# A change to a kernel

A Trainium2 kernel in raw Bass. Each change is traced through the code before it is run; then its result is given, and at the end why.

## The inputs

From the reference program:

~~~python
kernel_name = 'mk_prb_d1_jaxref_r4_85c1eb'
~~~

The reference program's inputs, by name, type and shape:

~~~text
L0_attn_x: float32 [4, 512, 512]
L0_attn_w_in: float32 [512, 2320]
L0_attn_conv_w: float32 [1280, 4]
L0_attn_conv_b: float32 [1280]
L0_attn_dt_bias: float32 [16]
L0_attn_A_log: float32 [16]
L0_attn_D: float32 [16]
L0_attn_norm_w: float32 [1024]
L0_attn_w_out: float32 [1024, 512]
L0_ffn_W1: float32 [2048, 512]
L0_ffn_W2: float32 [512, 2048]
L0_ffn_W3: float32 [2048, 512]
~~~

## The kernel

This version passes the check below. Parts that the changes do not touch are left out, as marked.

~~~python
import numpy as np
import concourse.bass as bass
from concourse import mybir
from contextlib import ExitStack
FP32, FP16, BF16, I32 = mybir.dt.float32, mybir.dt.float16, mybir.dt.bfloat16, mybir.dt.int32
ALU, ACT, AX = mybir.AluOpType, mybir.ActivationFunctionType, mybir.AxisListType
P = 128
NB, L, D = 4, 512, 512
KD = D // P
E, NH, HD, NS = 1024, 16, 64, 128
QE = E // P
CONV = E + 2 * NS
MC, MZ = CONV // P, E // P
TAPS = 4
NC = L // P
HF = 2048
JF = HF // P
# ... lines 18 to 20 left out
NT = MC + MZ + 2 * JF
PARTS, W2R = 5, 4
AHEAD = 3
FREE_BANK = 3
DT = 2 * E + 2 * NS
B_TILE, C_TILE = QE, QE + 1
CONV_ORDER = [B_TILE, C_TILE] + list(range(QE))
G0 = 4
N_FRONT = MC + MZ
G1_PIECES = ((4, 8), (8, 12), (12, 16), (16, 18))
RING = (("1", 0), ("3", 0), ("1", 1), ("3", 1), ("1", 2), ("3", 2), ("1", 3), ("3", 3))
NRING = 5
RING_AT = {key: n for n, key in enumerate(RING)}
# ... lines 34 to 45 stand in the diff
    "S": (6, 12, 20, 27),
    "R": (8, 16, 24, 35),
    "E": (None, 6, 14, 22),
    "Y": (6, 14, 22, 32),
    "N": (8, 16, 24, 34),
    "Q": (8, 16, 24, 34),
    "V": (10, 18, 26, 36),
    "W": (12, 20, 28, 38),
}
PREP_AT = {"LN": 35, "XT": 40, "DT": 41, "SUM": 48}
# ... lines 56 to 62 stand in the diff
def make_schedule(b):
    tiles = [(k, j) for j in range(JF) for k in "AU"] + [("G", j) for j in range(JF)]
# ... lines 65 to 69 left out
    else:
        for f in FRONT:
            if f == "P":
                seq += tiles[n:n + 2]
                n += 2
            else:
# ... lines 76 to 88 stand in the diff
        seq.append(item)
    return seq + tiles[n:] + [("OUT", 0)]
WEIGHTS, EVICTED = ("C", "Z", "A", "U"), ("C", "Z", "A", "U", "H")
SCHEDULES = [make_schedule(b) for b in range(NB)]
STREAMS = [[key for key in s if key[0] in WEIGHTS] for s in SCHEDULES]
POS = [{key: n for n, key in enumerate(s)} for s in STREAMS]
# ... lines 95 to 105 left out
def make_tanhs(b):
    stream, keys = STREAMS[b], []
    for n, key in enumerate(stream):
        keys += [key] * (key[0] in "ZA") + [stream[n - 1]] * (n > 0 and stream[n - 1][0] == "C")
    return keys
TANH_KEYS = [make_tanhs(b) for b in range(NB)]
# ... lines 112 to 117 stand in the diff
    def at(self, nb, i):
        assert nb * self.per_batch + self.start + i >= 0
        return nb * self.per_batch + (self.start + i + 1)
class Steps:
    def __init__(self, sem):
        self.sem, self.n = sem, 0
    def step(self, ins):
        ins.then_inc(self.sem, 1)
        self.n += 1
        return self.n
def build(nc, x, w_in, w_dt, w1, w3, w2, w_out, conv_w, conv_b, dt_bias, a_log, d_cols, norm_w, consts, out):
# ... lines 129 to 134 left out
    with ctx:
        def sb(name, shape, dt=FP32):
            return ctx.enter_context(nc.sbuf_tensor(name, shape, dt))
        def sem(name):
            return ctx.enter_context(nc.semaphore(name))
        con = sb("con", [P, 4 * P])
        ident, tri_le, tri_gt, ones = (con[:, i * P:(i + 1) * P] for i in range(4))
# ... lines 142 to 148 left out
        dtb, nega, dcol, nw = sb("dtb", [P, NH]), sb("nega", [P, NH]), sb("dcol", [P, QE]), sb("nw", [P, QE])
        IN0, IN1, W13, WO, W2 = range(5)
        scl, inv, total = sb("scl", [P, 5]), sb("inv", [P, 5]), sb("total", [P, 5])
        half = sb("half", [P, 5])
        row_sq = sb("row_sq", [P, 40])
        SQ_G0, SQ_G1, SQ_WO, SQ_13, SQ_W2 = 0, 4, 9, 18, 23
        nws = sb("nws", [P, QE])
# ... lines 156 to 162 stand in the diff
            a = arena[:, used[0]:used[0] + words]
            used[0] += words
            return a if dt == FP32 else a.bitcast(dt)
        def cut(v, n):
            return v.rearrange("p (a b) -> p a b", a=n)
        def at(start, words):
            return arena[:, start:start + words]
        hid_at = used[0]
        hid_hi, hid_lo = cut(view(JF * L // 2, FP16), JF), cut(view(JF * L // 2, FP16), JF)
        XT = cut(view(MC * L), MC)
        gz = cut(view(MZ * L), MZ)
        csbc_at = used[0]
        csbc, Eb = cut(view(NH * P), NH), cut(view(NH * P), NH)
        Xdt_at = used[0]
        Xdt, Xdec, ecsb, state, t1, XD, y = (view(E) for _ in range(7))
        Bs, Gm = view(P), view(P)
# ... lines 179 to 185 stand in the diff
        raw_at = used[0]
        raw = [cut(view(KD * P), KD) for _ in range(2)]
        parts = [view(KD * P, FP16) for _ in range(PARTS)]
        part_hi = [cut(v[:, 0:KD * P], KD) for v in parts]
        part_lo = [cut(v[:, KD * P:2 * KD * P], KD) for v in parts]
# ... lines 191 to 193 left out
        hs_at = used[0]
# ... lines 195 to 198 left out
        xraw = cut(view(NC * D), NC)
        racc_at = used[0]
        racc = cut(view(NC * D), NC)
        xr_at = used[0]
# ... lines 203 to 209 left out
        rstd, nmr, rp1, nmr_cur, rp1_cur = (view(NC) for _ in range(5))
        assert used[0] <= arena_words
        TILE = KD * P
        CHUNK = 4 * TILE
        staged = at(hid_at, 2 * G0 * TILE + 8 * TILE).rearrange("p (n c) -> p n c", c=TILE)
        ring = [at(csbc_at, CHUNK), at(csbc_at + CHUNK, CHUNK)] + [at(Xdt_at + k * CHUNK, CHUNK) for k in range(3)]
        spare_at = Xdt_at + 3 * CHUNK
# ... lines 217 to 225 stand in the diff
        wo_junk = at(yl_at, D // 2).bitcast(BF16)
        raws = [raw[0], raw[1]] + [cut(at(w2s_at + s * D, D), KD) for s in range(W2R)]
        def front_raw(p):
            return raw[p] if p < 2 else staged[:, p - 2, :].rearrange("p (k m) -> p k m", k=KD)
        def raw_tile(p):
            return front_raw(p) if p < N_FRONT else raws[(p - N_FRONT) % RAWS]
        ps = ctx.enter_context(nc.psum_tensor("ps", [P, 8 * L], FP32))
        def bank(i, n=1):
# ... lines 234 to 240 stand in the diff
        d_mid = [sem(f"d_mid{i}") for i in range(2)]
# ... lines 242 to 244 left out
        d_wst = [sem(f"d_wst{i}") for i in range(PARTS)]
        d_parts = [sem(f"d_parts{i}") for i in range(PARTS)]
# ... lines 247 to 249 left out
        sq_g0, sq_g1, sq_w2, sq_wo = sem("sq_g0"), sem("sq_g1"), sem("sq_w2"), sem("sq_wo")
        guards = sem("guards")
        sum_g0, sum_g1, sum_w2, sum_wo = sem("sum_g0"), sem("sum_g1"), sem("sum_w2"), sem("sum_wo")
# ... lines 253 to 259 stand in the diff
        signals = []
# ... lines 261 to 263 left out
        w_hi = signal("w_hi", NT)
        w_lo = signal("w_lo", NT)
# ... lines 266 to 269 left out
        xt_done = signal("xt_done", MC, 1)
# ... lines 271 to 286 left out
        xd_ok = signal("xd_ok", NC)
# ... lines 288 to 297 left out
        diag_read = signal("diag_read", NC, 1)
# ... lines 299 to 305 left out
        mamba_evac = signal("mamba_evac", NC, 1)
        ln_ok = signal("ln_ok", 1)
        xn_ok = signal("xn_ok", NC)
        pe_xt = signal("pe_xt", NC)
        xh_ok = signal("xh_ok", NC)
        xl_ok = signal("xl_ok", NC)
# ... lines 312 to 329 left out
        def group(p):
            return IN0 if p < G0 else IN1 if p < N_FRONT else W13
# ... lines 332 to 336 left out
        def load_raw(sp, p):
            q = p - N_FRONT
            if q >= RAWS:
                sp.wait_ge(w_lo.sem, w_lo.at(0, p - RAWS))
            elif q < 2:
# ... lines 342 to 350 stand in the diff
            sp.dma_start(h_raw[j % W2R], w2_mid[:, j, :]).then_inc(d_h[j % W2R], 16)
        def store_parts(sp, p):
            sp.wait_ge(w_lo.sem, w_lo.at(0, p))
            sp.dma_start(w_parts[POS[1][STREAMS[0][p]]], parts[p % PARTS]).then_inc(d_wst[p % PARTS], 16)
        def load_parts(sp, g):
            sp.wait_ge(tile_done.sem, tile_done.at(0, g - PARTS))
# ... lines 357 to 364 left out
        def load_ring(sp, n):
# ... lines 366 to 373 left out
            sp.dma_start(ring[n % NRING].rearrange("p (n c) -> p n c", n=4),
                         src[4 * k:4 * k + 4].rearrange("n p c -> p n c")).then_inc(d_ring[n % NRING], 16)
        @block.sync
        def _(sp):
# ... lines 378 to 380 left out
            sp.sem_inc(d_out, 1)
# ... lines 382 to 403 stand in the diff
                        if NT <= g < NB * NT:
                            load_parts(sp, g)
                    if kind == "K":
                        for n in range(NRING + 2 * i, min(NRING + 2 * i + 2, len(RING))):
                            load_ring(sp, n)
                    elif kind == "F":
                        sp.wait_ge(f_out_ok, i + 1)
                        sp.dma_start(w2_mid[i * 8:(i + 1) * 8].rearrange("a j d -> (a j) d"), w2m[i % 2]).then_inc(d_mid[i % 2], 16)
                    elif kind == "HL":
                        sp.wait_ge(esub_ok.sem, esub_ok.at(0, NC - 1))
                        for s in range(2):
                            sp.wait_ge(d_mid[s], 16 * (JF // 2))
                        for j in range(W2R):
                            load_h(sp, j)
                    elif kind == "H":
                        if i + W2R < JF:
                            load_h(sp, i + W2R)
                        sp.wait_ge(evac.sem, evicted(0, (kind, i)))
# ... lines 422 to 427 stand in the diff
                            sp.wait_ge(wo_l, QE)
                        sp.wait_ge(pe_xt.sem, pe_xt.at(b, NC - 1))
                        sp.dma_start(xraw, x[b + 1].rearrange("(t p) d -> p t d", p=P)).then_inc(d_xraw, 16)
                    elif kind == "U" and i >= JF - W2R and b > 0:
                        if b == 1 and i == JF - W2R:
                            for s in range(W2R):
                                sp.wait_ge(d_w2st[s], 16 * (JF // W2R))
# ... lines 435 to 441 left out
            sp.wait_ge(d_out, NB * NC * 16 + 1)
        def three(out_ap, lhs, rhs, n):
            for i in range(n):
                for s, (a, c) in enumerate(((0, 0), (0, 1), (1, 0))):
                    ins = nc.tensor.matmul(out_ap, lhs(i, a), rhs(i, c), start=(i == 0 and s == 0),
# ... lines 447 to 458 stand in the diff
        def pe_dt_proj(pe, nb):
            if nb == 0:
                pe.wait_ge(wdt_l, 1)
            pe.wait_ge(xl_ok.sem, xl_ok.at(nb, NC - 1))
            xs, ws = (xh, xl), (wdt_hi, wdt_lo)
            for t in range(NC):
                ins = three(bank(6)[:, t * NH:(t + 1) * NH], lambda k, a: xs[a][:, k, t * P:(t + 1) * P],
                            lambda k, c: ws[c][:, k, :], KD)
            ins.then_inc(pe_dt.sem, 1)
        def pe_cumsums(pe, nb):
# ... lines 469 to 472 left out
            for t in range(NC):
                ins = nc.tensor.matmul(bank(6)[0:NH, t * P:(t + 1) * P], av[:, t * NH:(t + 1) * NH], tri_le,
# ... lines 475 to 479 left out
        def _(pe):
# ... lines 481 to 487 left out
            for b in range(NB):
# ... lines 489 to 500 left out
                            pe.wait_ge(evac.sem, evicted(0, ("H", JF - 1)))
# ... lines 502 to 513 left out
                for kind, i in SCHEDULES[b]:
# ... lines 515 to 518 left out
                    elif kind == "G1S":
                        pe.wait_ge(scale_g0, 1)
                        pe.wait_ge(sq_g1, len(G1_PIECES))
                        pe_norm(pe, SQ_G1, SQ_G1 + 5, sum_g1)
                    elif kind == "K":
                        pe.wait_ge(scale_g1, 1)
                        pe.wait_ge(ones16_ok, 1)
                        if i > 0:
                            pe.wait_ge(k_read, i)
# ... lines 528 to 550 stand in the diff
                            pe.wait_ge(scale_w2, 1)
                        else:
                            pe.wait_ge(evac.sem, evicted(0, ("H", i - 1)))
                        pe.wait_ge(d_h[i % W2R], 16 * (i // W2R + 1))
                        nc.tensor.matmul(bank(4), had_b, h_raw[i % W2R], start=True, stop=True).then_inc(h_done, 1)
                    elif kind == "WOS":
                        pe.wait_ge(k_read, KC)
                        pe.wait_ge(sq_wo, QE)
                        pe_norm(pe, SQ_WO, SQ_WO + 9, sum_wo)
                    elif kind == "T":
# ... lines 561 to 570 left out
                        for q in range(QE):
                            ins = nc.tensor.transpose(bank(4, 2)[:, q * P:(q + 1) * P], XT[:, q, cols], ident)
# ... lines 573 to 576 left out
                    elif kind == "S":
                        pe.wait_ge(bs_ok.sem, bs_ok.at(b, c))
                        pe.wait_ge(gm_ok.sem, gm_ok.at(b, c))
                        if c > 0:
# ... lines 581 to 584 left out
                            for q in range(QE):
                                ins = nc.tensor.matmul(bank(6, 2)[:, q * P:(q + 1) * P], state[:, q * P:(q + 1) * P],
# ... lines 587 to 593 left out
                    elif kind == "Y":
# ... lines 595 to 597 left out
                        for h in range(NH):
                            r, q = HD * (h % 2), h // 2
                            ins = nc.tensor.matmul(bank(6, 2)[r:r + HD, q * P:(q + 1) * P], Xdt[:, h * HD:(h + 1) * HD],
# ... lines 601 to 621 left out
                    elif kind == "G":
                        pe.wait_ge(hid_l.sem, hid_l.at(b, i))
                        if b == 0:
                            pe.wait_ge(evac.sem, evicted(0, ("H", i)))
# ... lines 626 to 628 left out
                        for t in (0, FREE_BANK, 1, 2):
                            if i == 0 and t == FREE_BANK:
                                pe.wait_ge(mamba_evac.sem, mamba_evac.at(b, NC - 2))
                            elif i == 0:
                                pe.wait_ge(evac.sem, evicted(b, STREAMS[b][NT - 1]))
                            for s, (a, d) in enumerate(((0, 0), (0, 1), (1, 0))):
                                ins = nc.tensor.matmul(bank(t), hw[a][:, i, t * P:(t + 1) * P], w2s[i % W2R][:, d, :],
                                                       start=(i == 0 and s == 0), stop=(i == JF - 1 and s == 2),
                                                       skip_group_check=True)
# ... lines 638 to 643 stand in the diff
                    elif kind == "SUM":
                        pe_cumsums(pe, i)
        def act_xn(act, nb):
            act.wait_ge(ln_ok.sem, ln_ok.at(nb, 0))
# ... lines 648 to 655 stand in the diff
        def act_dt(act, steps, nb):
# ... lines 657 to 659 left out
            nc.scalar.activation(de, de, ACT.Exp, scale=-1.0).then_inc(dt_exp.sem, 1)
            act.wait_ge(dt_u.sem, dt_u.at(nb, 0))
            nc.scalar.activation(dl, du, ACT.Ln).then_inc(dt_ln.sem, 1)
        def act_sums(act, steps, nb):
# ... lines 664 to 670 left out
            nc.scalar.activation(csT, bank(6)[0:NH, :], ACT.Copy).then_inc(cst_ok.sem, 1)
            nc.scalar.activation(ecsT, bank(6)[0:NH, :], ACT.Exp).then_inc(ecst_ok.sem, 1)
# ... lines 673 to 676 left out
        @block.scalar
# ... lines 678 to 683 stand in the diff
            def square(junk, w, column, done):
# ... lines 685 to 697 stand in the diff
                else:
                    act.wait_ge(d_raw[(p - N_FRONT) % RAWS], ((p - N_FRONT) // RAWS + 1) * 16)
                    act.wait_ge(scale_13, 1)
                act.wait_ge(tile_done.sem, tile_done.at(0, p - PARTS))
                if p >= PARTS:
# ... lines 703 to 709 stand in the diff
            nc.scalar.activation(nega[:], nega[:], ACT.Exp).then_inc(alog_e, 1)
# ... lines 711 to 717 stand in the diff
                    if n < 2:
                        if b > 0:
                            act.wait_ge(evac.sem, evicted(b - 1, STREAMS[b - 1][NT - 1]))
                        return tb[n % 2]
                    kind, i = TANH_KEYS[b][n - 2]
                    if kind == "C":
                        act.wait_ge(xt_done.sem, xt_done.at(b, C_ORDER[i]))
# ... lines 725 to 727 left out
                def finish(key):
                    kind, i = key
                    p = POS[b][key]
                    src = tile_bank(b, key)
                    if kind == "C":
# ... lines 733 to 738 stand in the diff
                                             bias=cb[:, i:i + 1]).then_inc(acc_ok.sem, 1)
                    elif kind in "ZA":
                        slot = tanh_slot(key)
                        act.wait_ge(tile_done.sem, tile_done.at(b, p))
                        nc.scalar.activation(slot, src, ACT.Tanh, scale=(f_half if kind == "Z" else f_13)[:, 0:1]).then_inc(tanh_ok.sem, 1)
                    else:
# ... lines 745 to 747 left out
                        nc.scalar.activation(hid_hi[:, i, :], hs[i % 2], ACT.Copy).then_inc(hid_h.sem, 1)
# ... lines 749 to 752 left out
                        nc.scalar.activation(slot, acc[C_ORDER[last[1]] % 2], ACT.Tanh).then_inc(tanh_ok.sem, 1)
# ... lines 754 to 787 stand in the diff
                        act.wait_ge(scale_w2, 1)
                        if i < W2R:
                            act.wait_ge(w_lo.sem, w_lo.at(0, NT - 1))
# ... lines 791 to 793 left out
                        nc.scalar.activation(w2s[i % W2R][:, 0, :], bank(4), ACT.Copy, scale=f_had[:, 0:1]).then_inc(had_hi, 1)
# ... lines 795 to 818 left out
                    elif kind == "T":
                        if b == 0 and c == 0:
                            act.wait_ge(k_sums, KC)
                        act.wait_ge(mamba_evac.sem, mamba_evac.at(b, max(c - 2, -1)))
# ... lines 823 to 833 stand in the diff
                    elif kind == "S":
                        if c == 0:
                            act.wait_ge(pe_state.sem, pe_state.at(b, 0))
                            nc.scalar.activation(state, bank(4, 2), ACT.Copy).then_inc(state0_ok.sem, 1)
                    elif kind == "Y":
                        act.wait_ge(ygate_ok.sem, ygate_ok.at(b, c))
                        nc.scalar.activation(t1, y, ACT.Square, accum_out=ssum).then_inc(sq_ok.sem, 1)
# ... lines 841 to 883 left out
        def dve_xl(dve, nb, quarters=range(NC)):
            for t in quarters:
                dve.wait_ge(xh_ok.sem, xh_ok.at(nb, t))
                nc.vector.scalar_tensor_tensor(out=xl[:, :, t * P:(t + 1) * P], in0=xt_bank(nb, t).rearrange("p (k n) -> p k n", k=KD),
                                               scalar=XS, in1=xh[:, :, t * P:(t + 1) * P], op0=ALU.mult,
                                               op1=ALU.subtract).then_inc(xl_ok.sem, 1)
# ... lines 890 to 911 left out
        def _(dve):
            steps = Steps(dve_steps)
            nc.vector.memset(row_sq[:], 2.0 ** -60).then_inc(guards, 1)
            def to_scale(n, sums, op):
                v, h = total[:, n:n + 1], half[:, n:n + 1]
                k = steps.step(nc.vector.tensor_reduce(out=v, in_=sums, axis=AX.X, op=op))
                dve.wait_ge(steps.sem, k)
                k = steps.step(nc.vector.tensor_scalar(h.bitcast(I32), v.bitcast(I32), 1, 0x3F800000, ALU.logical_shift_right,
                                                       ALU.bitwise_and))
                dve.wait_ge(steps.sem, k)
                steps.step(nc.vector.tensor_scalar(scl[:, n:n + 1].bitcast(I32), h.bitcast(I32), -1, 204 << 23, ALU.mult, ALU.add))
                k = steps.step(nc.vector.tensor_scalar(inv[:, n:n + 1].bitcast(I32), h.bitcast(I32), 1, 50 << 23, ALU.mult, ALU.add))
# ... lines 924 to 936 stand in the diff
            dve.wait_ge(d_par, 16 * N_PAR)
            steps.step(nc.vector.tensor_scalar(cw[:, B_TILE:, :], cw[:, B_TILE:, :], f_half0[:, 0:1], None, ALU.mult))
            steps.step(nc.vector.tensor_scalar(cw[:, 0:2, :], cw[:, 0:2, :], f_half0[:, 0:1], None, ALU.mult))
# ... lines 940 to 953 stand in the diff
            dve.wait_ge(d_con, 16)
            steps.step(nc.vector.tensor_scalar(cmean[:], ones[:, 0:1], 1.0 / E, None, ALU.mult))
            nc.vector.tensor_copy(ones16, ones).then_inc(ones16_ok, 1)
            dve.wait_ge(alog_e, 1)
            steps.step(nc.vector.tensor_scalar(nega[:], nega[:], -1.0, None, ALU.mult))
            for b in range(NB):
# ... lines 960 to 965 left out
                def finish(key):
# ... lines 967 to 970 left out
                    if kind == "C":
# ... lines 972 to 978 left out
                        for s in range(1, TAPS):
                            ins = nc.vector.scalar_tensor_tensor(out=a[:, s:L], in0=src[:, 0:L - s],
# ... lines 981 to 1003 left out
                steps.step(nc.vector.tensor_copy(nmr_cur, nmr))
                for kind, i in SCHEDULES[b]:
# ... lines 1006 to 1013 stand in the diff
                    elif kind == "G1S":
                        dve.wait_ge(sum_g1, 1)
                        to_scale(IN1, bank(FREE_BANK)[:, 0:5], ALU.add)
# ... lines 1017 to 1025 left out
                    elif kind == "KS":
                        dve.wait_ge(k_read, KC)
                        to_scale(W13, row_sq[:, SQ_13:SQ_13 + KC + 1], ALU.max)
                        k = steps.step(nc.vector.tensor_scalar(f_13[:], inv[:, W13:W13 + 1], 0.5 / XS, None, ALU.mult))
                        dve.wait_ge(steps.sem, k)
# ... lines 1031 to 1037 stand in the diff
                                                               ALU.mult, ALU.mult))
                        dve.wait_ge(steps.sem, k)
                        steps.step(nc.vector.tensor_tensor(f_w2[:], f_w2[:], inv[:, W2:W2 + 1], ALU.mult))
                    elif kind == "H":
                        dve.wait_ge(had_hi, i + 1)
                        nc.vector.scalar_tensor_tensor(out=w2s[i % W2R][:, 1, :], in0=bank(4), scalar=f_had[:, 0:1],
                                                       in1=w2s[i % W2R][:, 0, :], op0=ALU.mult, op1=ALU.subtract).then_inc(evac.sem, 1)
# ... lines 1045 to 1134 left out
        def _(pool):
            for b in range(NB):
                for kind, i in SCHEDULES[b]:
                    c = i
                    if kind == "U":
                        pool.wait_ge(hid_h.sem, hid_h.at(b, i))
                        nc.gpsimd.tensor_tensor(hid_lo[:, i, :], hs[i % 2], hid_hi[:, i, :], ALU.subtract).then_inc(hid_l.sem, 1)
# ... lines 1142 to 1152 stand in the diff
                        pool.wait_ge(sums_ok.sem, sums_ok.at(b, 0))
                        pool.wait_ge(pe_diag.sem, pe_diag.at(b, c - 1))
                        nc.gpsimd.tensor_tensor(Eb, csbc, cs_s[:, c * NH:(c + 1) * NH].unsqueeze(2).to_broadcast([P, NH, P]),
                                                ALU.subtract).then_inc(esub_ok.sem, 1)
                        pool.wait_ge(esub_ok.sem, esub_ok.at(b, c))
# ... lines 1158 to 1163 stand in the diff
                                                    dec[:, c * NH:(c + 1) * NH].unsqueeze(2).to_broadcast([P, NH, HD]),
                                                    ALU.mult).then_inc(xdec_ok.sem, 1)
                    elif kind == "S" and c > 0:
                        pool.wait_ge(t1_ok.sem, t1_ok.at(b, c - 1))
                        pool.wait_ge(xd_ok.sem, xd_ok.at(b, c))
                        nc.gpsimd.tensor_tensor(XD, XD, t1, ALU.add).then_inc(t2_ok.sem, 1)
# ... lines 1170 to 1179 left out
def kernel(L0_attn_x, L0_attn_w_in, L0_attn_conv_w, L0_attn_conv_b, L0_attn_dt_bias, L0_attn_A_log, L0_attn_D,
# ... lines 1181 to 1184 left out
    w_in = np.asarray(L0_attn_w_in)
# ... lines 1186 to 1189 left out
    w2 = np.asarray(L0_ffn_W2).T.reshape(JF, 8, 16, D).transpose(2, 1, 0, 3).reshape(16, P, D)
# ... lines 1191 to 1194 left out
        "w_in": con(tiled(w_in, in_columns)),
# ... lines 1196 to 1214 left out
~~~

## The check

Each version is built for the chip and then run in the instruction-level simulator with its race detector on. The run must end, and the outputs must be finite and agree with the reference within bounds. A version can fail by a data race, a semaphore race, a deadlock, NaN or inf, wrong values, a read of memory that it has not written, or a refusal by the build. The simulator fills memory that was never written with NaN and refuses most reads of bytes that still belong to an earlier tile.

## Change 1, to the kernel above

~~~diff
--- before.py
+++ after.py
@@ -34,12 +34,18 @@
 KC = 4
 RAWS = 6
 RAW_LEAD = 8
-FIRST = ("B G1S C C0 DT C1 Z0 SUM C2 KA0 Z1 C3 K0 KA1 Z2 WOL C4 K1 KA2 Z3 C5 K2 KA3 Z4 C6 K3 KS Z5 C7 Z6 E0 Z7 F0 F1 "
-         "A0").split()
+FIRST = ("B G1Q C C0 G1S C1 Z0 DT C2 KA0 Z1 KA1 C3 Z2 K0 SUM KA2 C4 Z3 K1 KA3 C5 Z4 K2 C6 Z5 K3 KS WOL C7 E0 Z6 Z7 "
+         "F0 F1 F2 F3 A0").split()
+SPLITS = {0: (3,), 3: (4, 5, 6)}
 FRONT = "CZCCZCZCZCZCPCZCZCPZ"
-FIRST_AT = ([("WOQ", q, q // 2 + 1) for q in range(8)] + [("WOS", 0, 6)] + [("WOH", q, q // 2 + 7) for q in range(8)] +
-            [("XL", 0, 14), ("HL", 0, 28), ("W2S", 0, 29)] +
-            [("F", m, 4 * (m // 2) - 2 + m % 2) for m in range(2, JF)] + [("H", j, 30 + j) for j in range(JF)])
+FIRST_AT = ([("WOQ", q, q // 2 + 1) for q in range(8)] + [("WOS", 0, 6)] +
+            [("WOH", q, at) for q, at in enumerate((7, 7, 8, 8, 9, 10, 11, 12))] +
+            [("XL", 0, 15), ("HL", 0, 28), ("W2S", 0, 29)] +
+            [("F", m, at) for m, at in enumerate((2, 4, 6, 8, 10, 12, 14, 16, 18, 20, 22, 24), 4)] +
+            [("H", j, 30 + j) for j in range(JF)])
+STEP_FIRST = {"T": (3, 8, 17, 26), "E": (None, 7, 14, 22), "X": (4, 11, 18, 29), "Y": (7, 14, 22, 32), "N": (9, 16, 24, 34), "Q": (9, 16, 24, 34),
+              "V": (11, 18, 26, 36), "W": (14, 20, 28, 38)}
+PREP_FIRST = {"LN": 28}
 STEP_AT = {
     "T": (3, 7, 17, 26),
     "X": (3, 11, 18, 29),
@@ -56,7 +62,7 @@
 def first_front():
     tokens = []
     for t in FIRST:
-        head = t if t in ("G1S", "KS") or not t[-1].isdigit() else t[:-1]
+        head = t if t in ("G1S", "G1Q", "KS") or not t[-1].isdigit() else t[:-1]
         i = 0 if head == t else int(t[-1])
         tokens.append(("C", B_TILE) if t == "B" else ("C", C_TILE) if t == "C" else (head, i))
     return tokens
@@ -76,13 +82,13 @@
                 seq.append((f, (convs if f == "C" else gates).pop(0)))
             if seq[-1] == ("C", C_TILE):
                 seq.append(("E", 0))
-    steps = [(at, 0, (kind, b + 1)) for kind, at in PREP_AT.items() if b + 1 < NB]
+    steps = [(at if b else PREP_FIRST.get(kind, at), 0, (kind, b + 1)) for kind, at in PREP_AT.items() if b + 1 < NB]
     if b == 0:
         steps += [(at, 0, (kind, i)) for kind, i, at in FIRST_AT]
     elif b + 1 < NB:
         steps.append((12, 0, ("XL", 0)))
     steps += [(at, k, (kind, c)) for k, (kind, places) in enumerate(STEP_AT.items(), 1)
-              for c, at in enumerate(places) if at is not None]
+              for c, at in enumerate(places if b else STEP_FIRST.get(kind, places)) if at is not None]
     for at, _, item in sorted(steps):
         seq += tiles[n:at]
         n = max(n, at)
@@ -112,6 +118,10 @@
 TANH = [{key: n for n, key in enumerate(keys)} for keys in TANH_KEYS]
 NTANH = len(TANH[0])
 C_ORDER = {i: n for n, i in enumerate(CONV_ORDER)}
+def splits_at(p):
+    if p < max(SPLITS):
+        return SPLITS.get(p, ())
+    return SPLITS.get(p, (p + AHEAD,) if p + AHEAD < NT else ())
 class Signal:
     def __init__(self, sem, per_batch, start):
         self.sem, self.per_batch, self.start = sem, per_batch, start
@@ -156,7 +166,7 @@
         pool_mark, first = sb("pool_mark", [P, 1]), sb("first", [P, 1])
         f_in, f_half0, f_half, f_13, f_out, f_w2, f_had = (
             sb(n, [P, 1]) for n in ("f_in", "f_half0", "f_half", "f_13", "f_out", "f_w2", "f_had"))
-        arena_words = 45925
+        arena_words = 45669
         arena = sb("arena", [P, arena_words])
         used = [0]
         def view(words, dt=FP32):
@@ -179,7 +189,6 @@
         sqr, small = view(P), view(8)
         ssum, ytot, yhalf, yscl, yinv, nv, nr, ntmp = (small[:, i:i + 1] for i in range(8))
         row = view(1)
-        w2_junk = view(D // 2, BF16)
         yh = cut(view(E // 2, FP16), QE)
         yl_at = used[0]
         yl = cut(view(E // 2, FP16), QE)
@@ -217,9 +226,10 @@
         ones16 = at(spare_at, P // 2).bitcast(BF16)
         wdt_raw = cut(at(spare_at + P // 2, KD * NH), KD)
         assert P // 2 + KD * NH <= E
-        sq_act = at(xr_at, CHUNK // 2).bitcast(BF16)
-        sq_pool = at(hs_at, CHUNK // 2).bitcast(BF16)
-        w2_raw = [at(hid_at + ((m % 2) * JF // 2 + m // 2) * D, D) for m in range(JF)]
+        sq_act = [at(a, CHUNK // 2).bitcast(BF16) for a in (xr_at, racc_at)]
+        sq_pool = [at(a, CHUNK // 2).bitcast(BF16) for a in (hs_at, racc_at + CHUNK // 2)]
+        w2_pair = [at(hid_at + (k % 2) * JF // 2 * D + k // 2 * 2 * D, 2 * D) for k in range(JF // 2)]
+        w2_raw = [w2_pair[m // 2][:, m % 2 * D:(m % 2 + 1) * D] for m in range(JF)]
         w2m = [at(acc_at + s * D, D) for s in range(2)]
         h_raw = [at(csbc_at + s * D, D) for s in range(W2R)]
         wo_raw = cut(at(xraw_at, QE * D), QE)
@@ -234,7 +244,7 @@
             return ps[:, i * L:(i + n) * L]
         d_con, d_had, d_par = sem("d_con"), sem("d_had"), sem("d_par")
         d_x0 = [sem(f"d_x0_{t}") for t in range(NC)]
-        d_g0, d_wo = sem("d_g0"), sem("d_wo")
+        d_g0, d_wdt, d_wo = [sem("d_g0_0"), sem("d_g0_1")], sem("d_wdt"), sem("d_wo")
         d_g1 = [sem(f"d_g1_{k}") for k in range(len(G1_PIECES))]
         d_ring = [sem(f"d_ring{i}") for i in range(NRING)]
         d_w2r = [sem(f"d_w2r{k}") for k in range(JF // 2)]
@@ -253,7 +263,7 @@
         scale_g0, scale_g1, scale_13, scale_w2, scale_wo = (
             sem(n) for n in ("scale_g0", "scale_g1", "scale_13", "scale_w2", "scale_wo"))
         k_act, k_pool, k_sums, k_read = sem("k_act"), sem("k_pool"), sem("k_sums"), sem("k_read")
-        ones16_ok = sem("ones16_ok")
+        ones16_ok, xn_act, xn_dve = sem("ones16_ok"), sem("xn_act"), sem("xn_dve")
         wdt_h, wdt_l, wo_h, wo_l, alog_e = sem("wdt_h"), sem("wdt_l"), sem("wo_h"), sem("wo_l"), sem("alog_e")
         f_done, f_out_ok, h_done, had_hi = (
             sem(n) for n in ("f_done", "f_out_ok", "h_done", "had_hi"))
@@ -342,9 +352,9 @@
                 sp.wait_ge(w_lo.sem, w_lo.at(0, q))
             sp.dma_start(raws[q % RAWS].rearrange("p k m -> p (k m)"), weight_tile(STREAMS[0][p])).then_inc(d_raw[q % RAWS], 16)
         def load_w2_raw(sp, k):
-            sp.wait_ge(w_lo.sem, w_lo.at(0, G0 - 2 + JF // 2 + k))
-            for m in (2 * k, 2 * k + 1):
-                sp.dma_start(w2_raw[m], w2[m]).then_inc(d_w2r[k], 16)
+            sp.wait_ge(w_lo.sem, w_lo.at(0, k + 3 if k % 2 == 0 else k + 10))
+            sp.dma_start(w2_pair[k].rearrange("p (n d) -> p n d", n=2),
+                         w2[2 * k:2 * k + 2].rearrange("n p d -> p n d")).then_inc(d_w2r[k], 16)
         def load_h(sp, j):
             if j >= W2R:
                 sp.wait_ge(h_done, j - W2R + 1)
@@ -382,22 +392,21 @@
             for t in range(NC):
                 sp.dma_start(xraw[:, t, :], x[0, t * P:(t + 1) * P, :]).then_inc(d_x0[t], 16)
             sp.dma_start(at(raw_at, 2 * TILE).rearrange("p (n c) -> p n c", n=2),
-                         w_in[0:2].rearrange("n p c -> p n c")).then_inc(d_g0, 16)
-            sp.dma_start(staged[:, 0:2, :], w_in[2:4].rearrange("n p c -> p n c")).then_inc(d_g0, 16)
-            sp.dma_start(wdt_raw.rearrange("p k h -> p (k h)"), w_dt).then_inc(d_g0, 16)
+                         w_in[0:2].rearrange("n p c -> p n c")).then_inc(d_g0[0], 16)
+            sp.dma_start(staged[:, 0:2, :], w_in[2:4].rearrange("n p c -> p n c")).then_inc(d_g0[1], 16)
             for k, (lo, hi) in enumerate(G1_PIECES):
                 sp.dma_start(staged[:, lo - 2:hi - 2, :], w_in[lo:hi].rearrange("n p c -> p n c")).then_inc(d_g1[k], 16)
+            store_parts(sp, 0)
             for n in range(NRING):
                 load_ring(sp, n)
-            store_parts(sp, 0)
             for b in range(NB):
                 for kind, i in SCHEDULES[b]:
                     if kind in WEIGHTS:
                         p = POS[b][kind, i]
                         if b == 0 and p + 1 < NT:
                             store_parts(sp, p + 1)
-                        if b == 0 and 0 <= p + 1 - (G0 - 2 + JF // 2) < JF // 2:
-                            load_w2_raw(sp, p + 1 - (G0 - 2 + JF // 2))
+                        if b == 0 and 9 <= p < 9 + JF // 2:
+                            load_w2_raw(sp, p - 9)
                         if b == 0 and N_FRONT <= p + RAW_LEAD < NT:
                             load_raw(sp, p + RAW_LEAD)
                         g = b * NT + p + PARTS - 1
@@ -422,6 +431,7 @@
                         sp.dma_start(w2_parts[i].rearrange("p (a d) -> p a d", a=2), w2s[i % W2R]).then_inc(d_w2st[i % W2R], 16)
                     elif kind == "WOL":
                         sp.wait_ge(pe_xt.sem, pe_xt.at(0, NC - 1))
+                        sp.wait_ge(k_sums, KC)
                         sp.dma_start(wo_raw, w_out.rearrange("(q p) d -> p q d", p=P)).then_inc(d_wo, 16)
                     elif kind == "XL":
                         if b == 0:
@@ -447,12 +457,17 @@
                                            stop=(i == n - 1 and s == 2))
             return ins
         def xt_bank(nb, t):
-            return bank(6 + t % 2) if nb else bank(4 + t)
+            return bank((6, 7, 5, 6)[t] if nb == 1 else 4 + t)
         def pe_transposes(pe, nb, quarters=range(NC)):
             for t in quarters:
-                pe.wait_ge(xn_ok.sem, xn_ok.at(nb, t))
-                if t >= 2 and nb > 0:
-                    pe.wait_ge(xl_ok.sem, xl_ok.at(nb, t - 2))
+                if nb > 0:
+                    pe.wait_ge(xn_ok.sem, xn_ok.at(nb - 1, t))
+                elif t < NC - 1:
+                    pe.wait_ge(xn_dve, t + 1)
+                else:
+                    pe.wait_ge(xn_act, 1)
+                if nb == 1 and t == 3:
+                    pe.wait_ge(xl_ok.sem, xl_ok.at(nb, 0))
                 for k in range(KD):
                     ins = nc.tensor.transpose(xt_bank(nb, t)[:, k * P:(k + 1) * P], xraw[:, t, k * P:(k + 1) * P], ident)
                 ins.then_inc(pe_xt.sem, 1)
@@ -528,23 +543,23 @@
                         pe.wait_ge(k_act, i + 1)
                         for k in range(KD):
                             nc.tensor.matmul(bank(FREE_BANK), ones16,
-                                             sq_act.rearrange("p (n k m) -> p n k m", n=4, k=KD)[:, :, k, :],
+                                             sq_act[i % 2].rearrange("p (n k m) -> p n k m", n=4, k=KD)[:, :, k, :],
                                              start=(k == 0), stop=False)
                         pe.wait_ge(k_pool, 4 * (i + 1))
                         for k in range(KD):
                             ins = nc.tensor.matmul(bank(FREE_BANK), ones16,
-                                                   sq_pool.rearrange("p (n k m) -> p n k m", n=4, k=KD)[:, :, k, :],
+                                                   sq_pool[i % 2].rearrange("p (n k m) -> p n k m", n=4, k=KD)[:, :, k, :],
                                                    start=False, stop=(k == KD - 1))
                         ins.then_inc(k_sums, 1)
                     elif kind == "F":
                         to = claim((kind, i))
                         pe.wait_ge(d_had, 16)
-                        pe.wait_ge(d_w2r[i // 2], 32)
+                        pe.wait_ge(d_w2r[i // 2], 16)
                         nc.tensor.matmul(to, had_a, w2_raw[i], start=True, stop=True).then_inc(f_done, 1)
                     elif kind == "W2S":
-                        pe.wait_ge(sq_w2, JF)
+                        pe.wait_ge(sq_w2, JF // 2)
                         pe.wait_ge(xdt_ok.sem, xdt_ok.at(0, NC - 1))
-                        nc.tensor.matmul(bank(4)[:, 0:JF + 1], ones, row_sq[:, SQ_W2:SQ_W2 + JF + 1], start=True,
+                        nc.tensor.matmul(bank(4)[:, 0:JF // 2 + 1], ones, row_sq[:, SQ_W2:SQ_W2 + JF // 2 + 1], start=True,
                                          stop=True).then_inc(sum_w2, 1)
                     elif kind == "H":
                         if i == 0:
@@ -638,6 +653,7 @@
                         ins.then_inc(w2_used.sem, 1)
                     elif kind == "XT":
                         pe.wait_ge(diag_read.sem, diag_read.at(b, NC - 1))
+                        pe.wait_ge(mamba_evac.sem, mamba_evac.at(b, NC - 1))
                         pe_transposes(pe, i)
                     elif kind == "DT":
                         pe_dt_proj(pe, i)
@@ -648,8 +664,8 @@
             for t in range(NC):
                 nc.scalar.activation(xraw[:, t, :], xraw[:, t, :], ACT.Identity, bias=nmr[:, t:t + 1],
                                      scale=rstd[:, t:t + 1]).then_inc(xn_ok.sem, 1)
-        def act_xh(act, nb):
-            for t in range(NC):
+        def act_xh(act, nb, quarters=range(NC)):
+            for t in quarters:
                 act.wait_ge(pe_xt.sem, pe_xt.at(nb, t))
                 nc.scalar.activation(xh[:, :, t * P:(t + 1) * P], xt_bank(nb, t).rearrange("p (k n) -> p k n", k=KD),
                                      ACT.Copy, scale=XS).then_inc(xh_ok.sem, 1)
@@ -678,6 +694,7 @@
         def _(act):
             steps = Steps(act_steps)
             act.dma_start(con[:], consts[:, 0:4 * P]).then_inc(d_con, 16)
+            act.dma_start(wdt_raw.rearrange("p k h -> p (k h)"), w_dt).then_inc(d_wdt, 16)
             for dst, src in ((cw, conv_w), (cb, conv_b), (dtb, dt_bias), (nega, a_log), (dcol, d_cols), (nw, norm_w)):
                 act.dma_start(dst[:], src).then_inc(d_par, 16)
             act.dma_start(hads[:], consts[:, 4 * P:6 * P]).then_inc(d_had, 16)
@@ -685,13 +702,17 @@
                 nc.scalar.activation(junk, w, ACT.Square, accum_out=row_sq[:, column:column + 1]).then_inc(done, 1)
             act.wait_ge(guards, 1)
             nc.scalar.activation(first[:], row_sq[:, SQ_G0 + 3:SQ_G0 + 4], ACT.Square)
-            act.wait_ge(d_g0, 48)
-            square(sq_act[:, 0:2 * TILE], at(raw_at, 2 * TILE), SQ_G0, sq_g0)
+            act.wait_ge(d_g0[0], 16)
+            square(sq_act[0][:, 0:2 * TILE], at(raw_at, 2 * TILE), SQ_G0, sq_g0)
             act.wait_ge(sq_g0, 1)
-            square(sq_act[:, 0:2 * TILE], at(hid_at, 2 * TILE), SQ_G0 + 1, sq_g0)
+            act.wait_ge(d_g0[1], 16)
+            square(sq_act[0][:, 0:2 * TILE], at(hid_at, 2 * TILE), SQ_G0 + 1, sq_g0)
             act.wait_ge(sq_g0, 2)
-            square(sq_act[:, 0:KD * NH], wdt_raw.rearrange("p k h -> p (k h)"), SQ_G0 + 2, sq_g0)
-            act_xh(act, 0)
+            act.wait_ge(d_wdt, 16)
+            square(sq_act[0][:, 0:KD * NH], wdt_raw.rearrange("p k h -> p (k h)"), SQ_G0 + 2, sq_g0)
+            act.wait_ge(ln_ok.sem, ln_ok.at(0, 0))
+            nc.scalar.activation(xraw[:, NC - 1, :], xraw[:, NC - 1, :], ACT.Identity, bias=nmr[:, NC - 1:NC],
+                                 scale=rstd[:, NC - 1:NC]).then_inc(xn_act, 1)
             def split_hi(p):
                 if p < N_FRONT:
                     act.wait_ge(scale_g0 if p < G0 else scale_g1, 1)
@@ -703,7 +724,10 @@
                     act.wait_ge(d_wst[p % PARTS], (p // PARTS) * 16)
                 n = group(p)
                 nc.scalar.activation(part_hi[p % PARTS], raw_tile(p), ACT.Copy, scale=scl[:, n:n + 1]).then_inc(w_hi.sem, 1)
-            for p in range(AHEAD):
+            act_xh(act, 0, (0, 1))
+            split_hi(0)
+            act_xh(act, 0, (2, 3))
+            for p in range(1, AHEAD):
                 split_hi(p)
             nc.scalar.activation(wdt_hi[:], wdt_raw, ACT.Copy, scale=scl[:, IN0:IN0 + 1]).then_inc(wdt_h, 1)
             act.wait_ge(d_par, 16 * N_PAR)
@@ -711,7 +735,7 @@
             for k in range(2):
                 act.wait_ge(d_g1[k], 16)
                 act.wait_ge(sq_g0 if k == 0 else sq_g1, 3 if k == 0 else k)
-                square(sq_act, staged[:, G1_PIECES[k][0] - 2:G1_PIECES[k][1] - 2, :].rearrange("p n c -> p (n c)"), SQ_G1 + k, sq_g1)
+                square(sq_act[0], staged[:, G1_PIECES[k][0] - 2:G1_PIECES[k][1] - 2, :].rearrange("p n c -> p (n c)"), SQ_G1 + k, sq_g1)
             for b in range(NB):
                 def tanh_slot(key):
                     n = TANH[b][key]
@@ -733,6 +757,8 @@
                         n = C_ORDER[i]
                         act.wait_ge(tile_done.sem, tile_done.at(b, p))
                         act.wait_ge(xt_done.sem, xt_done.at(b, max(n - 2, -1)))
+                        if b == 0 and n == 0:
+                            act.wait_ge(scale_g0, 2)
                         if b == 1 and n < 2:
                             act.wait_ge(d_mid[n], 16 * (JF // 2))
                         nc.scalar.activation(acc[n % 2], src, ACT.Identity, scale=cw[:, i, TAPS - 1:TAPS],
@@ -754,34 +780,35 @@
                 for kind, i in SCHEDULES[b]:
                     c = i
                     if kind in WEIGHTS:
-                        if b == 0 and POS[0][kind, i] + AHEAD < NT:
-                            split_hi(POS[0][kind, i] + AHEAD)
+                        if b == 0:
+                            for p in splits_at(POS[0][kind, i]):
+                                split_hi(p)
                         finish((kind, i))
-                    elif kind == "G1S":
+                    elif kind == "G1Q":
                         for k in range(2, len(G1_PIECES)):
                             act.wait_ge(d_g1[k], 16)
                             act.wait_ge(sq_g1, k)
                             lo, hi = G1_PIECES[k]
-                            square(sq_act[:, 0:(hi - lo) * TILE], staged[:, lo - 2:hi - 2, :].rearrange("p n c -> p (n c)"),
+                            square(sq_act[0][:, 0:(hi - lo) * TILE], staged[:, lo - 2:hi - 2, :].rearrange("p n c -> p (n c)"),
                                    SQ_G1 + k, sq_g1)
                     elif kind == "KA":
                         n = RING_AT["1", i]
                         act.wait_ge(d_ring[n % NRING], 16 * (n // NRING + 1))
                         if i == 0:
                             act.wait_ge(sq_g1, len(G1_PIECES))
-                        else:
-                            act.wait_ge(k_sums, i)
-                        nc.scalar.activation(sq_act, ring[n % NRING], ACT.Square).then_inc(k_act, 1)
+                        elif i >= 2:
+                            act.wait_ge(k_sums, i - 1)
+                        nc.scalar.activation(sq_act[i % 2], ring[n % NRING], ACT.Square).then_inc(k_act, 1)
                     elif kind == "F":
-                        act.wait_ge(d_w2r[i // 2], 32)
-                        if i > 0:
-                            act.wait_ge(sq_w2, i)
-                        square(w2_junk, w2_raw[i], SQ_W2 + i, sq_w2)
-                        act.wait_ge(f_done, i + 1)
                         if i == 0:
                             act.wait_ge(xt_done.sem, xt_done.at(0, MC - 1))
                         elif i >= 2:
                             act.wait_ge(d_mid[i % 2], 16 * (i // 2))
+                        if i % 2 == 0:
+                            act.wait_ge(d_w2r[i // 2], 16)
+                            square(w2m[0].bitcast(BF16), w2_pair[i // 2], SQ_W2 + i // 2, sq_w2)
+                            act.wait_ge(sq_w2, i // 2 + 1)
+                        act.wait_ge(f_done, i + 1)
                         nc.scalar.activation(w2m[i % 2], tile_bank(0, (kind, i)), ACT.Copy).then_inc(f_out_ok, 1)
                     elif kind == "H":
                         act.wait_ge(h_done, i + 1)
@@ -823,11 +850,6 @@
                         act.dma_start(xr[c % 2], x[b, c * P:(c + 1) * P, :]).then_inc(d_xr[c % 2], 16)
                         act.wait_ge(pe_b.sem, pe_b.at(b, c))
                         nc.scalar.activation(Bs, bank(6)[:, 0:P], ACT.Copy).then_inc(bs_ok.sem, 1)
-                        act.wait_ge(diag_read.sem, diag_read.at(b, c - 1))
-                        for q in range(QE):
-                            ins = nc.scalar.activation(XD[:, q * P:(q + 1) * P], XT[:, q, c * P:(c + 1) * P], ACT.Copy,
-                                                       scale=dcol[:, q:q + 1])
-                        ins.then_inc(xd_ok.sem, 1)
                     elif kind == "X":
                         act.wait_ge(emin_ok.sem, emin_ok.at(b, c))
                         nc.scalar.activation(Eb, Eb, ACT.Exp).then_inc(eexp_ok.sem, 1)
@@ -924,13 +946,22 @@
                 dve.wait_ge(steps.sem, k)
             dve_ln(dve, steps, 0)
             dve.wait_ge(ln_ok.sem, ln_ok.at(0, 0))
-            for t in range(NC):
+            for t in range(NC - 1):
                 nc.vector.tensor_scalar(xraw[:, t, :], xraw[:, t, :], rstd[:, t:t + 1], nmr[:, t:t + 1], ALU.mult,
-                                        ALU.add).then_inc(xn_ok.sem, 1)
+                                        ALU.add).then_inc(xn_dve, 1)
             dve.wait_ge(sum_g0, 1)
             to_scale(IN0, bank(FREE_BANK)[:, 0:4], ALU.add)
             dve.nop().then_inc(scale_g0, 1)
+            def split_lo(p):
+                dve.wait_ge(w_hi.sem, w_hi.at(0, p))
+                n = group(p)
+                nc.vector.scalar_tensor_tensor(out=part_lo[p % PARTS], in0=raw_tile(p), scalar=scl[:, n:n + 1],
+                                               in1=part_hi[p % PARTS], op0=ALU.mult, op1=ALU.subtract).then_inc(w_lo.sem, 1)
             dve_xl(dve, 0, (0, 1))
+            split_lo(0)
+            dve_xl(dve, 0, (2, 3))
+            for p in range(1, AHEAD):
+                split_lo(p)
             steps.step(nc.vector.tensor_scalar(f_in[:], inv[:, IN0:IN0 + 1], 1 / XS, None, ALU.mult))
             k = steps.step(nc.vector.tensor_scalar(f_half0[:], inv[:, IN0:IN0 + 1], 0.5 / XS, None, ALU.mult))
             dve.wait_ge(steps.sem, k)
@@ -940,14 +971,6 @@
             k = steps.step(nc.vector.tensor_scalar(cb[:], cb[:], 0.5, None, ALU.mult))
             dve.wait_ge(steps.sem, k)
             dve.nop().then_inc(scale_g0, 1)
-            dve_xl(dve, 0, (2, 3))
-            def split_lo(p):
-                dve.wait_ge(w_hi.sem, w_hi.at(0, p))
-                n = group(p)
-                nc.vector.scalar_tensor_tensor(out=part_lo[p % PARTS], in0=raw_tile(p), scalar=scl[:, n:n + 1],
-                                               in1=part_hi[p % PARTS], op0=ALU.mult, op1=ALU.subtract).then_inc(w_lo.sem, 1)
-            for p in range(AHEAD):
-                split_lo(p)
             dve.wait_ge(wdt_h, 1)
             nc.vector.scalar_tensor_tensor(out=wdt_lo[:], in0=wdt_raw, scalar=scl[:, IN0:IN0 + 1], in1=wdt_hi[:],
                                            op0=ALU.mult, op1=ALU.subtract).then_inc(wdt_l, 1)
@@ -1006,8 +1029,9 @@
                     c = i
                     if kind in WEIGHTS:
                         p = POS[b][kind, i]
-                        if b == 0 and p + AHEAD < NT:
-                            split_lo(p + AHEAD)
+                        if b == 0:
+                            for q in splits_at(p):
+                                split_lo(q)
                         finish((kind, i))
                         if kind != "C" and p > 1 and STREAMS[b][p - 2][0] == "C":
                             silu_conv(STREAMS[b][p - 2])
@@ -1031,7 +1055,7 @@
                         dve.nop().then_inc(scale_13, 1)
                     elif kind == "W2S":
                         dve.wait_ge(sum_w2, 1)
-                        to_scale(W2, bank(4)[:, 0:JF + 1], ALU.add)
+                        to_scale(W2, bank(4)[:, 0:JF // 2 + 1], ALU.add)
                         nc.vector.tensor_scalar(f_had[:], scl[:, W2:W2 + 1], float(np.float32(1 / np.sqrt(HF))), None,
                                                 ALU.mult).then_inc(scale_w2, 1)
                         k = steps.step(nc.vector.tensor_scalar(f_w2[:], inv[:, W13:W13 + 1], inv[:, W13:W13 + 1], 1 / HID,
@@ -1142,11 +1166,11 @@
                     elif kind == "KA":
                         n = RING_AT["3", i]
                         pool.wait_ge(d_ring[n % NRING], 16 * (n // NRING + 1))
-                        if i > 0:
-                            pool.wait_ge(k_sums, i)
+                        if i >= 2:
+                            pool.wait_ge(k_sums, i - 1)
                         for s in range(4):
                             piece = slice(s * TILE, (s + 1) * TILE)
-                            nc.gpsimd.tensor_tensor(sq_pool[:, piece], ring[n % NRING][:, piece], ring[n % NRING][:, piece],
+                            nc.gpsimd.tensor_tensor(sq_pool[i % 2][:, piece], ring[n % NRING][:, piece], ring[n % NRING][:, piece],
                                                     ALU.mult).then_inc(k_pool, 1)
                     elif kind == "E":
                         pool.wait_ge(d_csbc, (b * NC + (c + 1)) * 16)
@@ -1158,6 +1182,10 @@
                         nc.gpsimd.tensor_tensor(pool_mark[:], ones[:, 0:1], ones[:, 0:1], ALU.mult)
                         nc.gpsimd.tensor_scalar(Eb, Eb, 0.0, -3.0e38, ALU.min, ALU.max).then_inc(emin_ok.sem, 1)
                     elif kind == "T":
+                        pool.wait_ge(xt_done.sem, xt_done.at(b, MC - 1))
+                        pool.wait_ge(diag_read.sem, diag_read.at(b, c - 1))
+                        nc.gpsimd.tensor_tensor(XD.rearrange("p (q l) -> p q l", q=QE), XT[:, 0:QE, c * P:(c + 1) * P],
+                                                dcol[:].unsqueeze(2).to_broadcast([P, QE, P]), ALU.mult).then_inc(xd_ok.sem, 1)
                         if c < NC - 1:
                             pool.wait_ge(xdt_ok.sem, xdt_ok.at(b, c))
                             nc.gpsimd.tensor_tensor(Xdec.rearrange("p (h d) -> p h d", h=NH), Xdt.rearrange("p (h d) -> p h d", h=NH),
~~~

### Trace

1. Hunks in order.
   - FIRST reordered, with G1Q split from G1S; SPLITS, `STEP_FIRST` and `PREP_FIRST` are new; F, WOH and XL are moved.
   - `splits_at` is added; `w2_junk` goes and the arena loses 256 words.
   - `sq_act` and `sq_pool` get two slots, the second ones on `racc`; `w2_pair` is new.
   - `d_g0` splits in two and gains `d_wdt`; `xn_act` and `xn_dve` are new.
   - `load_w2_raw` moves a pair per DMA; `store_parts(0)` precedes the ring loads; WOL also waits on `k_sums`.
   - `xt_bank` changes; K, F and W2S follow the new slots and counts; XT waits on `mamba_evac`.
   - The prologue is interleaved; the first conv waits on `scale_g0` 2; XD moves from Scalar to Pool.

2. Space. `w2_junk` was 512/2 = 256 words, and 45925 − 256 = 45669. The sum moves with the constant.

3. Splits. The prologue does 0, 1, 2. `splits_at(0)` = (3,), 1 and 2 give nothing, 3 gives (4,5,6), 4 gives 7, and 38-style indices run to NT−1. Each tile is split once, in order, on both engines. Does tile 4 at position 3 find its scale? FIRST gives B, G1Q, C, C0, G1S, C1, so `scale_g1` comes from G1S just before position 3. PE needs `sq_g1` 4, which Scalar finishes at G1Q. Tiles 5 and 6 need `tile_done` 0 and 1, already issued, and stores 0 and 1, which SP issues early. No cycle.

4. Prologue. PE transposes 0 to 2 wait `xn_dve` 1, 2, 3 and transpose 3 waits `xn_act` 1. Scalar writes quarter 3 after `ln_ok`, which follows the statistics. Scalar's `act_xh(0,1)`, then `split_hi(0)`, needs `scale_g0` 1, which Vector raises before `dve_xl(0,1)`. Vector's `split_lo(0)` needs `w_hi` 0, and the orders match. `scale_g0` 2 follows `split_lo(2)`, which needs `split_hi(2)`, and Scalar does that before its first conv. That wait also orders the scaled `cw` and `cb`. `w_dt` is now covered by `d_wdt` 16.

5. `xn_ok`. Batch 0 no longer raises it, and batch nb waits `xn_ok.at(nb - 1, t)`, which is 1 to 4 for nb = 1. The counts agree on the printed lines.

6. Double slots. `CHUNK` is 2048 words. A bf16 slot takes 1024, so `racc` (NC*D = 2048) holds exactly both second slots. KA1 writes slot 1 with no `k_sums` wait, and it is the first user. KA2 waits `k_sums` 1 and KA3 waits 2, so PE has read each slot. Could `wo_raw` (4096 words, over `xraw` and `racc`) land too early? `sp.wait_ge(k_sums, KC)` closes it, and SP has already issued every ring load by K1. Ring loads now follow `w_lo` 0, so Pool's KA1 write is also after Vector's LayerNorm.

7. W2 pairs. Even k covers staged tiles k and k+1, so p = k+2 and k+3, and the wait is `w_lo` k+3. Odd k starts at 4096 + (k−1)/2·1024, staged k+7 and k+8, so p = k+9 and k+10, and the wait is `w_lo` k+10. k = 7 waits tile 17 at SP position 16, and Vector splits 17 at position 14. One DMA raises 16, and PE and Scalar wait 16.

8. F against the hidden buffers. U0..U3 overwrite pairs 0 and 1, read by F0..F3, which come before A0. U4 is tile index 9, and F7 is at 8. U8 is 17, F11 at 16. U12 is 25, F15 at 24. Scalar waits `f_done` for each before a later U write, and Pool's low halves follow `hid_h`. Closed.

9. Junk square. `w2m[0].bitcast(BF16)` holds 1024 elements, equal to 2·D. At i = 0 `xt_done` of all convs frees `acc`. At i = 2 `d_mid[0]` 16 means the store has left, and `sq_w2` separates junk from eviction. The last even trip, i = 14, waits 112 = 16·7. W2S sums eight columns plus guard 31, still inside 40, and waits 8.

10. XD on Pool. Operands are SBUF only, as the Trainium skill requires of GPSIMD in its GPSIMD page: [128,8,128] with `dcol` broadcast. Who orders `dcol` for Pool? Vector waits `d_par` before scaling `cw`, and Pool waits `xt_done` of the last conv, which follows. XD also lies in ring slot 4, read by Scalar at KA2. The later convs pass Scalar after KA2, so the same wait covers it. The earlier XD value is protected by `diag_read` c−1, the wait Scalar used. Does Pool stall? T1 (8) waits Y0 (7), for which Pool has already done E0 and xd 0, and E1 waits `d_csbc`, `sums_ok` and `pe_diag` 0.

11. Removed Scalar waits. Scalar loses `diag_read`; its `Bs` copy preceded that wait, its Exp waits `emin_ok`, and its square waits `ygate_ok`. No printed access depended on it.

12. Banks at XT. nb = 1 uses 6, 7, 5, 6, and the last waits `xl_ok` (1,0), which follows Scalar's read too. Bank 4 is avoided while H runs there. nb ≥ 2 uses 4 to 7 behind `mamba_evac` of chunk 3 (W at 38, XT at 40). The PSUM page of the Trainium skill makes same-bank, same-quadrant overlap an error; these waits rule it out if the unseen W bank is covered by `mamba_evac`. DT into bank 6 waits all four `xl_ok`.

13. Step moves. W0 at 14 follows WOH at 12 and precedes T2 at 17, which waits its `mamba_evac`. XL at 15 waits `wo_l`. LN(1) at 28 reads `xraw` after XL; its scratch lines are left out, and `nmr_cur` is copied beforehand. The `csbc` issuer is left out too, yet E0 still follows K3.

14. Weighing. No fault follows from printed lines. The riskiest new access is Pool's XD write over ring slot 4 together with its read of `dcol`, closed by `pool.wait_ge(xt_done.sem, xt_done.at(b, MC - 1))`. Next are the `racc` slots, closed by the WOL wait. The remaining doubt is in hidden users of `racc`, LN scratch and `xn_ok`; a data race would be the likeliest failure. The forecast is a pass.

Verdict before the run: it passes the check (chance of passing: 77 in 100).

### Result

The version passed the check. It also gave the right result on a Trainium2 chip.

## Why change 1 passed

A near version failed with a semaphore race:

~~~text
SemaphoreRace: DVE (I-7744) increments semaphore 238:xn_ok from 3 to 4 and is not ordered after PE (I-814)'s wait for it >= 1, which can be met by DVE (I-7740) (incremented it to 1) and also by this update: on hardware the wait may pass after either.
~~~

From that version to this one:

~~~diff
--- before.py
+++ after.py
@@ -44,5 +44,5 @@
             [("F", m, at) for m, at in enumerate((2, 4, 6, 8, 10, 12, 14, 16, 18, 20, 22, 24), 4)] +
             [("H", j, 30 + j) for j in range(JF)])
-STEP_FIRST = {"X": (4, 11, 18, 29), "Y": (7, 14, 22, 32), "N": (9, 16, 24, 34), "Q": (9, 16, 24, 34),
+STEP_FIRST = {"T": (3, 8, 17, 26), "E": (None, 7, 14, 22), "X": (4, 11, 18, 29), "Y": (7, 14, 22, 32), "N": (9, 16, 24, 34), "Q": (9, 16, 24, 34),
               "V": (11, 18, 26, 36), "W": (14, 20, 28, 38)}
 PREP_FIRST = {"LN": 28}
@@ -264,5 +264,5 @@
             sem(n) for n in ("scale_g0", "scale_g1", "scale_13", "scale_w2", "scale_wo"))
         k_act, k_pool, k_sums, k_read = sem("k_act"), sem("k_pool"), sem("k_sums"), sem("k_read")
-        ones16_ok, xn_act = sem("ones16_ok"), sem("xn_act")
+        ones16_ok, xn_act, xn_dve = sem("ones16_ok"), sem("xn_act"), sem("xn_dve")
         wdt_h, wdt_l, wo_h, wo_l, alog_e = sem("wdt_h"), sem("wdt_l"), sem("wo_h"), sem("wo_l"), sem("alog_e")
         f_done, f_out_ok, h_done, had_hi = (
@@ -461,5 +461,10 @@
         def pe_transposes(pe, nb, quarters=range(NC)):
             for t in quarters:
-                pe.wait_ge(xn_ok.sem, xn_ok.at(nb, t))
+                if nb > 0:
+                    pe.wait_ge(xn_ok.sem, xn_ok.at(nb - 1, t))
+                elif t < NC - 1:
+                    pe.wait_ge(xn_dve, t + 1)
+                else:
+                    pe.wait_ge(xn_act, 1)
                 if nb == 1 and t == 3:
                     pe.wait_ge(xl_ok.sem, xl_ok.at(nb, 0))
@@ -944,7 +949,5 @@
             for t in range(NC - 1):
                 nc.vector.tensor_scalar(xraw[:, t, :], xraw[:, t, :], rstd[:, t:t + 1], nmr[:, t:t + 1], ALU.mult,
-                                        ALU.add).then_inc(xn_ok.sem, 1)
-            dve.wait_ge(xn_act, 1)
-            dve.nop().then_inc(xn_ok.sem, 1)
+                                        ALU.add).then_inc(xn_dve, 1)
             dve.wait_ge(sum_g0, 1)
             to_scale(IN0, bank(FREE_BANK)[:, 0:4], ALU.add)
~~~

The easiest place to break was the handoff of the first batch's `xraw` quarters to PE, now written by two engines. In the near version Vector raised `xn_ok` from three `tensor_scalar` instructions, then ran `dve.wait_ge(xn_act, 1)` and `dve.nop().then_inc(xn_ok.sem, 1)`. The PSUM page of the Trainium skill states that a nop is a sequencer instruction, whose increment waits only for the dispatch of earlier engine work. The wait on `xn_act` covers Scalar's quarter and says nothing about Vector's own three.

The nop's increment could therefore arrive first and let PE read quarter 0 unfinished. The message matches: I-7744, likely the nop, takes `xn_ok` from 3 to 4, and PE's wait for 1 could also be met by it instead of I-7740, likely the first `tensor_scalar`.

Here `xn_dve` is raised only by Vector's three engine instructions, `xn_act` only by Scalar's quarter 3, and PE waits for each directly. `xn_ok` starts at batch 1, so `xn_ok.at(nb - 1, t)` keeps its count right. Before the change Vector wrote all four quarters and raised `xn_ok` from those writes. The `scale_g0` nops follow waits on `steps.sem`, which close the same gap. The deciding rule comes from the skill page, and the message confirms it.

The trace in hindsight. The forecast was right. Step 4 holds the deciding lines: PE waits `xn_dve` 1, 2, 3 and `xn_act` 1. It treats them as counts and never asks whether a different increment could meet each wait, which is the risk the near run exposes. Step 5 recounts `xn_ok` correctly as 1 to 4 for nb = 1. Steps 12, 13 and 14 left the W bank, the LN scratch, the `csbc` issuer and hidden users of `racc` and `xn_ok` to unprinted lines; the pass settles these doubts for the simulator, and the chip run gave the right result.

To carry over. When a buffer's writes are divided between engines, check for each wait which increments can meet it. A nop that forwards another engine's signal does not show that its own engine's earlier instructions have completed, so look for a completion wait before it or a separate semaphore for each writer.
